# A change to a kernel

A Trainium2 kernel in Tile for eight cores. Each change is traced through the code before it is run; then its result is given, and at the end why.

## The inputs

From the reference program:

~~~python
kernel_name = 'mk_adj_preln_d4_adj_r2_cc2d4e'
~~~

The reference program's inputs, by name, type and shape, before any split over the cores:

~~~text
x: bfloat16 [8, 1024, 128]
adj: bfloat16 [8, 1024, 1024]
L0_gnn_eps: bfloat16 [1]
L0_gnn_W1: bfloat16 [128, 256]
L0_gnn_b1: bfloat16 [256]
L0_gnn_W2: bfloat16 [256, 128]
L0_gnn_b2: bfloat16 [128]
L1_gnn_W: bfloat16 [128, 128]
L1_gnn_b: bfloat16 [128]
L2_gnn_W_q: bfloat16 [128, 128]
L2_gnn_W_k: bfloat16 [128, 128]
L2_gnn_W_v: bfloat16 [128, 128]
L2_gnn_W_e: bfloat16 [8, 1]
L2_gnn_W_o: bfloat16 [128, 128]
L3_gnn_W: bfloat16 [4, 128, 128]
L3_gnn_w1: bfloat16 [4, 128]
L3_gnn_b1: bfloat16 [4]
L3_gnn_w2: bfloat16 [4, 128]
L3_gnn_b2: bfloat16 [4]
L3_gnn_alpha: bfloat16 [4]
L3_gnn_bias: bfloat16 [4, 128]
~~~

## The kernel

This version passes the check below.

~~~python
import concourse.bass as bass
import concourse.tile as tile
from concourse import mybir
from concourse.masks import make_identity
from concourse.kernels.custom_comms.mesh import tile_mesh_allgather_device
F32 = mybir.dt.float32
BF = mybir.dt.bfloat16
ALU = mybir.AluOpType
ACT = mybir.ActivationFunctionType
AX = mybir.AxisListType
P = 128
NT = 8
N = 1024
D = 128
HW = 512
def input_shard_spec():
    core = ("core_a", "core_b", "hbm")
    return {"x": (core, None, None), "adj": (core, None, None)}
def kernel(tc, ins, outs):
    nc = tc.nc
    out = outs[0]
    from contextlib import ExitStack
    with ExitStack() as st:
        cp = st.enter_context(tc.tile_pool(name="const", bufs=1))
        wk = st.enter_context(tc.tile_pool(name="work", bufs=2))
        sm = st.enter_context(tc.tile_pool(name="small", bufs=4))
        ps = st.enter_context(tc.tile_pool(name="psum", bufs=1, space=bass.MemoryType.PSUM))
        ET_ = mybir.EngineType
        body(ExitStack, gather, tc, nc, ins, out, cp, wk, sm, ps, lambda: tc.manual_schedule(engines={ET_.PE, ET_.Activation, ET_.DVE}))
def body(ExitStack, send, tc, nc, ins, out, cp, wk, sm, ps, manual):
    V, S, G, T = nc.vector, nc.scalar, nc.gpsimd, nc.tensor
    def big(dt=F32, shape=None):
        return ps.tile(shape or [P, 1024], dt, name="S", tag="S", bufs=3)
    def small(dt=F32, shape=None, tag=None):
        return ps.tile(shape or [P, 512], dt, name="A", tag="A", bufs=2)
    idb = cp.tile([P, P], BF, name="idb")
    make_identity(nc, idb[:])
    ones = cp.tile([P, P], BF, name="ones")
    G.memset(ones[:], 1.0)
    epsc = cp.tile([P, 1], F32, name="epsc")
    V.memset(epsc[:], 1e-5)
    wrm = cp.tile([P, HW], BF, name="wrm")
    V.memset(wrm[:], 0.001)
    S.preload_act_table_set("natural_log_exp_and_others")
    xb = cp.tile([P, NT, D], BF, name="xb", tag="xb")
    xin = ins["x"][0].rearrange("(a p b) d -> p a b d", a=2, p=P, b=4)
    adj = ins["adj"][0].rearrange("(a p b) m -> a b p m", a=2, p=P, b=4)
    adjN = cp.tile([P, NT, N], BF, name="adjN", tag="adjN")
    W1 = cp.tile([P, 256], BF, name="W1")
    W2 = cp.tile([P, 2, D], BF, name="W2")
    L1W = cp.tile([P, D], BF, name="L1W")
    Wqkvo = cp.tile([P, 4, D], BF, name="Wqkvo")
    W3 = cp.tile([P, 4, D], BF, name="W3")
    sv = cp.tile([P, 23], BF, name="sv")
    b2 = cp.tile([P, D], BF, name="b2")
    l1b = cp.tile([P, D], BF, name="l1b")
    biasb = cp.tile([P, 512], BF, name="biasb")
    w12 = cp.tile([P, 2, 4], BF, name="w12")
    def ld(o, i):
        nc.sync.dma_start(out=o, in_=i)
    def lda(t):
        ld(adjN[:, t, :], adj[t // 4, t % 4])
    ld(xb[:].rearrange("p (a b) d -> p a b d", a=2), xin)
    lda(0)
    ld(sv[:, 0:1], ins["L0_gnn_eps"][:].partition_broadcast(P))
    lda(1)
    ld(sv[:, 1:3], ins["L0_gnn_b1"].rearrange("(k p) -> p k", p=P))
    lda(2)
    ld(b2[:], ins["L0_gnn_b2"][:].partition_broadcast(P))
    lda(3)
    ld(W1[:], ins["L0_gnn_W1"][:, :])
    lda(4)
    ld(W2[:], ins["L0_gnn_W2"].rearrange("(k p) d -> p k d", p=P))
    lda(5)
    lda(6)
    lda(7)
    ld(L1W[:], ins["L1_gnn_W"][:, :])
    for i, nm in enumerate(("q", "k", "v", "o")):
        ld(Wqkvo[:, i, :], ins["L2_gnn_W_" + nm][:, :])
    ld(l1b[:], ins["L1_gnn_b"][:].partition_broadcast(P))
    ld(sv[:, 3:11], ins["L2_gnn_W_e"].rearrange("h o -> (h o)").partition_broadcast(P))
    ld(sv[:, 11:15], ins["L3_gnn_alpha"][:].partition_broadcast(P))
    b12 = cp.tile([P, 8], BF, name="b12")
    G.memset(b12[:], 0.0)
    ld(b12[0:1, 0:4], ins["L3_gnn_b1"].rearrange("(o h) -> o h", o=1))
    ld(b12[1:2, 0:4], ins["L3_gnn_b2"].rearrange("(o h) -> o h", o=1))
    ld(W3[:], ins["L3_gnn_W"].rearrange("h f o -> f h o"))
    ld(w12[:, 0, :], ins["L3_gnn_w1"].rearrange("h o -> o h"))
    ld(w12[:, 1, :], ins["L3_gnn_w2"].rearrange("h o -> o h"))
    ld(biasb[:], ins["L3_gnn_bias"].rearrange("h o -> (h o)").partition_broadcast(P))
    xs = cp.tile([P, NT, D], F32, name="xs")
    def ln_bn1(src, t0, nt):
        bss = []
        for t in range(t0, t0 + nt):
            bs = sm.tile([P, 6], F32, name="bs", bufs=9)
            V.bn_stats(out=bs[:], in_=src[:, t, :])
            bss.append(bs)
        return bss
    def ln_ag(bss):
        mv = sm.tile([P, NT, 2], F32, name="mv")
        for k in range(len(bss)):
            V.bn_aggr(out=mv[:, k, :], in_=bss[k][:])
        return mv
    def ln_bn(src, t0, nt):
        return ln_ag(ln_bn1(src, t0, nt))
    def ln_rs(mv, nt):
        lnv = sm.tile([P, NT], F32, name="lnv")
        S.activation(lnv[:, :nt], mv[:, :nt, 1], ACT.Ln, bias=epsc[:])
        rs = sm.tile([P, NT], F32, name="rs")
        S.activation(rs[:, :nt], lnv[:, :nt], ACT.Exp, scale=-0.5)
        return rs
    def ln_nm(mv, rs, t0, nt, extra=None):
        if extra is not None:
            V.tensor_tensor(rs[:, :nt], rs[:, :nt], extra[:, t0:t0 + nt], op=ALU.mult)
        nm = sm.tile([P, NT], F32, name="nm")
        V.scalar_tensor_tensor(nm[:, :nt], mv[:, :nt, 0], -1.0, rs[:, :nt], op0=ALU.mult, op1=ALU.mult)
        return nm
    def ln_apply(dst, src, t0, nt, rs, nm, nact=2):
        ys = []
        for k in range(nt):
            t = t0 + k
            if k < nact:
                S.activation(dst[:, t, 0:D], src[:, t, :], ACT.Relu, bias=nm[:, k:k + 1], scale=rs[:, k:k + 1])
            else:
                y = sm.tile([P, D], F32, name="lny")
                V.tensor_scalar(y[:], src[:, t, :], rs[:, k:k + 1], nm[:, k:k + 1], op0=ALU.mult, op1=ALU.add)
                ys.append((t, y))
        for t, y in ys:
            V.tensor_scalar(dst[:, t, 0:D], y[:], 0.0, None, op0=ALU.max)
    h0 = cp.tile([P, NT, D], BF, name="h0", tag="hA")
    adjT = cp.tile([P, NT, N], BF, name="adjT")
    svf = cp.tile([P, 23], F32, name="svf")
    eps1, we, al = svf[:, 0:1], svf[:, 3:11], svf[:, 11:15]
    b1 = svf[:, 1:3]
    epsI = cp.tile([P, P], BF, name="epsI")
    weI = cp.tile([P, 8, P], BF, name="weI")
    wT = cp.tile([P, 5, D], BF, name="wT")
    o1 = cp.tile([P, 2, N], BF, name="o1", tag="zp")
    h1 = cp.tile([P, NT, D], BF, name="h1")
    h0T = cp.tile([P, N], BF, name="h0T", tag="h0T")
    deg = cp.tile([P, NT], F32, name="deg")
    dpos = cp.tile([P, NT], F32, name="dpos")
    dinv = cp.tile([P, NT], F32, name="dinv")
    amax = cp.tile([P, NT], BF, name="amax")
    G.tensor_copy(out=svf[:, 0:3], in_=sv[:, 0:3])
    G.tensor_tensor(xs[:], xb[:], b2[:].unsqueeze(1).to_broadcast([P, NT, D]), op=ALU.add)
    def colblk(a, t, b):
        return a[:, t, :].rearrange("p (a q b) -> p a b q", a=2, q=P, b=4)[:, b // 4, b % 4, :]
    def Tst(t):
        pt = small(BF, [P, NT, P])
        for b in range(NT):
            T.transpose(pt[:, b, :], colblk(adjN, t, b), idb[:])
        return pt
    def Tev(t, pt):
        if t % 2 == 0:
            S.copy(out=adjT[:, :, t * P:(t + 1) * P], in_=pt[:])
        else:
            V.tensor_copy(out=adjT[:, :, t * P:(t + 1) * P], in_=pt[:])
    pag = big()
    pdb = big(F32, [P, 2, 512])
    pcc = big(F32, [P, NT, D])
    def Ast(c):
        c0 = c * 256
        pa = pag[:, c0:c0 + 256]
        for m in range(NT):
            T.matmul(pa, lhsT=h0[:, m, :], rhs=adjT[:, m, c0:c0 + 256], start=(m == 0), stop=(m == NT - 1))
            if m < 2:
                T.matmul(pag[:, c0 + m * P:c0 + (m + 1) * P], lhsT=h0[:, 2 * c + m, :], rhs=epsI[:], start=False, stop=False, skip_group_check=True)
    def Aev(c):
        c0 = c * 256
        S.copy(out=h0T[:, c0:c0 + 256], in_=pag[:, c0:c0 + 256])
    def Dmm(c):
        for t in (2 * c, 2 * c + 1):
            for m in range(NT):
                T.matmul(pdb[:, 0, t:t + 1], lhsT=adjT[:, m, t * P:(t + 1) * P], rhs=ones[:, 0:1], start=(m == 0), stop=(m == NT - 1))
    def Dst():
        V.tensor_scalar(deg[:], pdb[:, 0, 0:NT], 1.0, None, op0=ALU.add)
        V.tensor_scalar(dpos[:], deg[:], 0.0, None, op0=ALU.is_gt)
        V.tensor_scalar(dinv[:], deg[:], 1e-18, None, op0=ALU.max)
        S.activation(dinv[:], dinv[:], ACT.Ln)
        S.activation(dinv[:], dinv[:], ACT.Exp, scale=-0.5)
    def Dfin():
        V.tensor_tensor(dinv[:], dinv[:], dpos[:], op=ALU.mult)
    def Bst(c):
        c0 = c * 256
        pa = pdb[:, 1, :].rearrange("p (k n) -> p k n", k=2)
        for k in range(2):
            T.matmul(pa[:, k, :], lhsT=W1[:, k * P:(k + 1) * P], rhs=h0T[:, c0:c0 + 256], start=True, stop=True)
        S.activation(o1[:, 0, c0:c0 + 256], pa[:, 0, :], ACT.Relu, bias=b1[:, 0:1])
        V.tensor_scalar(o1[:, 1, c0:c0 + 256], pa[:, 1, :], b1[:, 1:2], 0.0, op0=ALU.add, op1=ALU.max)
    def Cst(c):
        cs = slice(2 * c, 2 * c + 2)
        for t in (2 * c, 2 * c + 1):
            for k in range(2):
                T.matmul(pcc[:, t, :], lhsT=o1[:, k, t * P:(t + 1) * P], rhs=W2[:, k, :], start=(k == 0), stop=(k == 1))
        V.tensor_tensor(xs[:, cs, :], xs[:, cs, :], pcc[:, cs, :], op=ALU.add)
    def Mx(t):
        m1 = wk.tile([P, 512], BF, name="m1")
        V.tensor_tensor(m1[:], adjN[:, t, 0:512], adjN[:, t, 512:1024], op=ALU.max)
        m2 = wk.tile([P, 256], BF, name="m2")
        V.tensor_tensor(m2[:], m1[:, 0:256], m1[:, 256:512], op=ALU.max)
        V.reduce_max(amax[:, t:t + 1], m2[:], axis=AX.X)
    qkw = cp.tile([P, 2, 2, 4, 32], BF, name="qkw")
    G.memset(qkw[:], 0.0)
    wTr = wT[:].rearrange("p w (g h d) -> p w g h d", g=2, h=4)
    a1T = cp.tile([P, N], BF, name="a1T", tag="aggT")
    h2 = cp.tile([P, NT, D], BF, name="h2", tag="hA")
    h2T = cp.tile([P, N], BF, name="h2T")
    qk = cp.tile([P, 2, 2, N], BF, name="qk", tag="qk")
    vx = cp.tile([P, NT, 8, 17], BF, name="vx")
    maskT = cp.tile([P, NT, N], BF, name="maskT")
    def mask(j):
        V.tensor_scalar(maskT[:, j, :], adjT[:, j, :], 0.0, None, op0=ALU.not_equal)
    def warm(n, ps_):
        for _ in range(n):
            T.matmul(ps_, lhsT=wrm[:, 0:P], rhs=wrm[:], start=True, stop=True)
    def early():
        warm(8, pdb[:, 1, :])
        p0 = Tst(0)
        p1 = Tst(1)
        m0 = ln_bn(xb, 0, 4)
        s0 = ln_rs(m0, 4)
        m1 = ln_bn(xb, 4, 4)
        n0 = ln_nm(m0, s0, 0, 4)
        ln_apply(h0, xb, 0, 4, s0, n0)
        s1 = ln_rs(m1, 4)
        warm(2, pdb[:, 1, :])
        Tev(0, p0)
        n1 = ln_nm(m1, s1, 4, 4)
        Tev(1, p1)
        ln_apply(h0, xb, 4, 4, s1, n1)
        p2 = Tst(2)
        p3 = Tst(3)
        V.scalar_tensor_tensor(epsI[:], idb[:], eps1, idb[:], op0=ALU.mult, op1=ALU.add)
        Tev(2, p2)
        Tev(3, p3)
        Ast(0)
        p4 = Tst(4)
        Aev(0)
        p5 = Tst(5)
        Tev(4, p4)
        Tev(5, p5)
        Bst(0)
        Ast(1)
        p6 = Tst(6)
        Aev(1)
        Cst(0)
        p7 = Tst(7)
        Tev(6, p6)
        Tev(7, p7)
        Bst(1)
        bA = ln_bn1(xs, 0, 2)
        Ast(2)
        Aev(2)
        Cst(1)
        Dmm(0)
        Bst(2)
        bA += ln_bn1(xs, 2, 2)
        Ast(3)
        Aev(3)
        Dmm(1)
        Cst(2)
        Bst(3)
        Dmm(2)
        Dmm(3)
        bB = ln_bn1(xs, 4, 2)
        Dst()
        mA = ln_ag(bA)
        sA = ln_rs(mA, 4)
        Dfin()
        Cst(3)
        nA = ln_nm(mA, sA, 0, 4, dinv)
        pw = small(BF, [P, NT, P])
        T.transpose(pw[:, 4, :], L1W[:], idb[:])
        for i in range(4):
            T.transpose(pw[:, i, :], Wqkvo[:, i, :], idb[:])
        warm(5, pdb[:, 1, :])
        ln_apply(h1, xs, 0, 4, sA, nA, 3)
        bB += ln_bn1(xs, 6, 2)
        mB = ln_ag(bB)
        sB = ln_rs(mB, 4)
        S.copy(out=wT[:], in_=pw[:, 0:5, :])
        pa1 = big()
        def agg1(m):
            for nh in range(2):
                T.matmul(pa1[:, nh * HW:(nh + 1) * HW], lhsT=h1[:, m, :], rhs=adjT[:, m, nh * HW:(nh + 1) * HW], start=(m == 0), stop=(m == NT - 1))
            if m < 7:
                T.matmul(pa1[:, m * P:(m + 1) * P], lhsT=h1[:, m, :], rhs=idb[:], start=False, stop=False, skip_group_check=True)
            if m == 6:
                T.matmul(pa1[:, 7 * P:8 * P], lhsT=h1[:, 7, :], rhs=idb[:], start=False, stop=False, skip_group_check=True)
        for m in range(4):
            agg1(m)
        nB = ln_nm(mB, sB, 4, 4, dinv)
        ln_apply(h1, xs, 4, 4, sB, nB)
        for m in range(4, NT):
            agg1(m)
        V.tensor_scalar(qkw[:, 0, :, :, 0:16], wTr[:, 0], 0.25, None, op0=ALU.mult)
        V.tensor_copy(out=qkw[:, 1, :, :, 0:16], in_=wTr[:, 1])
        for j in range(5):
            mask(j)
        Mx(0)
        V.tensor_copy(out=a1T[:, 0:HW], in_=pa1[:, 0:HW])
        S.copy(out=a1T[:, HW:N], in_=pa1[:, HW:N])
        pl1 = big(F32, [P, NT, D])
        def W1st(hf):
            for t in range(hf * 4, hf * 4 + 4):
                T.matmul(pl1[:, t, :], lhsT=a1T[:, t * P:(t + 1) * P], rhs=wT[:, 4, :], start=True, stop=True)
        def l1t(hf, a, b, tmp=None):
            t0 = hf * 4
            if tmp is None:
                tmp = wk.tile([P, 4, D], F32, name="l1tmp", bufs=1)
            for t in range(t0 + a, t0 + b):
                V.scalar_tensor_tensor(tmp[:, t - t0, :], pl1[:, t, :], dinv[:, t:t + 1], l1b[:], op0=ALU.mult, op1=ALU.add)
            return tmp
        def l1x(hf, tmp):
            hs = slice(hf * 4, hf * 4 + 4)
            V.scalar_tensor_tensor(xs[:, hs, :], tmp[:], 0.0, xs[:, hs, :], op0=ALU.max, op1=ALU.add)
        W1st(0)
        t0_ = l1t(0, 0, 4)
        W1st(1)
        l1x(0, t0_)
        mA = ln_bn(xs, 0, 4)
        sA = ln_rs(mA, 4)
        warm(8, pdb[:, 1, :])
        t1_ = l1t(1, 0, 2)
        nA = ln_nm(mA, sA, 0, 4)
        ln_apply(h2, xs, 0, 4, sA, nA, 2)
        l1t(1, 2, 4, t1_)
        transpose_rows(h2T, h2, 0, 4)
        l1x(1, t1_)
        mB = ln_bn(xs, 4, 4)
        qkst(0, 0)
        sB = ln_rs(mB, 4)
        vst(0)
        nB = ln_nm(mB, sB, 4, 4)
        ln_apply(h2, xs, 4, 4, sB, nB, 2)
    G.tensor_copy(out=svf[:, 3:15], in_=sv[:, 3:15])
    for h in range(8):
        G.tensor_scalar(weI[:, h, :], idb[:], we[:, h:h + 1], None, op0=ALU.mult)
    G.memset(vx[:, :, :, 16:17], 1.0)
    def transpose_rows(dst, src, t0, nt, act=False):
        pt = small(BF, [P, NT, P])
        for t in range(t0, t0 + nt):
            T.transpose(pt[:, t - t0, :], src[:, t, 0:D], idb[:])
        (S.copy if act else V.tensor_copy)(out=dst[:, t0 * P:(t0 + nt) * P], in_=pt[:, :nt, :].rearrange("p a b -> p (a b)"))
    def qkst(hf, g, ws_=(0, 1)):
        sl = slice(hf * HW, (hf + 1) * HW)
        for w in ws_:
            pa = small()
            T.matmul(pa[:], lhsT=qkw[:, w, g].rearrange("p h d -> p (h d)"), rhs=h2T[:, sl], start=True, stop=True)
            if w == 0:
                V.tensor_copy(out=qk[:, g, 0, sl], in_=pa[:])
            else:
                S.copy(out=qk[:, g, 1, sl], in_=pa[:])
    def vst(hf):
        pa = small(F32, [P, 4, 8, 16])
        for q in range(4):
            t = hf * 4 + q
            T.matmul(pa[:, q].rearrange("p h d -> p (h d)"), lhsT=h2T[:, t * P:(t + 1) * P], rhs=wT[:, 2, :], start=True, stop=True)
        V.tensor_copy(out=vx[:, hf * 4:hf * 4 + 4, :, 0:16], in_=pa[:])
    amd = cp.tile([P, NT, P], BF, name="amd", tag="zm")
    amB = cp.tile([P, N], BF, name="amB", tag="h0T")
    dfT = cp.tile([P, NT, N], BF, name="dfT", tag="adjN")
    MT = cp.tile([P, NT, N], BF, name="MT")
    ET = cp.tile([P, NT, N], BF, name="ET")
    W3T = cp.tile([P, 4, D], BF, name="W3T")
    ww1 = cp.tile([P, 4, P], BF, name="ww1")
    ww1f = cp.tile([P, 4], F32, name="ww1f")
    ww2 = cp.tile([P, 8], BF, name="ww2")
    rcA = cp.tile([P, 4, 16], F32, name="rcA")
    okf = cp.tile([P, 2, 4, 8], BF, name="okf")
    okr = cp.tile([P, 2, 4, 16], BF, name="okr")
    flag = cp.tile([P, 1], mybir.dt.int32, name="flag")
    fsq = cp.tile([P, 2, 4, 8], F32, name="fsq")
    w3s = cp.tile([P, 4, D], BF, name="w3s")
    w3a = cp.tile([P, 4, D], BF, name="w3a")
    oma = cp.tile([P, 4], F32, name="oma")
    i4 = cp.tile([P, 4, P], BF, name="i4")
    G.tensor_copy(out=i4[:], in_=idb[:].unsqueeze(1).to_broadcast([P, 4, P]))
    row0 = cp.tile([P, P], BF, name="row0")
    G.memset(row0[:], 0.0)
    G.memset(row0[0:1, :], 1.0)
    qI = cp.tile([P, P], BF, name="qI")
    h3 = cp.tile([P, NT, D + 1], BF, name="h3")
    G.memset(h3[:, :, D:D + 1], 1.0)
    h3T = cp.tile([P, N], BF, name="h3T")
    fts = cp.tile([P, NT, 4, D + 1], BF, name="fts")
    rB = cp.tile([P, 4, N], BF, name="rB")
    tj = cp.tile([P, NT, 4], F32, name="tj")
    vj = cp.tile([P, NT, 4], F32, name="vj")
    def w3prep1():
        pw = small(BF, [P, NT, P])
        for h in range(4):
            T.transpose(pw[:, h, :], W3[:, h, :], idb[:])
        V.tensor_copy(out=W3T[:], in_=pw[:, 0:4, :])
    def w3prep2():
        pf = small(F32, [P, 2, 4])
        for w in range(2):
            for h in range(4):
                T.matmul(pf[:, w, h:h + 1], lhsT=W3T[:, h, :], rhs=w12[:, w, h:h + 1], start=True, stop=True)
        V.tensor_copy(out=ww1f[:], in_=pf[:, 0, :])
        V.tensor_copy(out=ww2[:, 0:4], in_=pf[:, 1, :])
        V.tensor_copy(out=ww2[:, 4:8], in_=pf[:, 0, :])
        G.tensor_copy(out=ww1[:], in_=ww1f[:].unsqueeze(2).to_broadcast([P, 4, P]))
    def w3prep3():
        V.tensor_scalar(oma[:], al, -1.0, 1.0, op0=ALU.mult, op1=ALU.add)
        for h in range(4):
            V.tensor_scalar(w3s[:, h, :], W3[:, h, :], oma[:, h:h + 1], None, op0=ALU.mult)
    def w3prep4():
        for h in range(4):
            V.tensor_scalar(w3a[:, h, :], W3[:, h, :], al[:, h:h + 1], None, op0=ALU.mult)
        V.tensor_scalar(qI[:], idb[:], 0.25, None, op0=ALU.mult)
    def amx1():
        G.tensor_copy(out=amd[:], in_=amax[:].unsqueeze(2).to_broadcast([P, NT, P]))
    def amx2(hf):
        pm = small()
        for t in range(4):
            T.matmul(pm[:, t * P:(t + 1) * P], lhsT=amd[:, hf * 4 + t, :], rhs=idb[:], start=True, stop=True)
        V.tensor_copy(out=amB[:, hf * HW:(hf + 1) * HW], in_=pm[:])
    def dft(j):
        G.tensor_tensor(dfT[:, j, :], adjT[:, j, :], amB[:], op=ALU.subtract)
    def mtq(j):
        S.activation(MT[:, j, 0:HW], dfT[:, j, 0:HW], ACT.Exp, scale=1e9)
    fill = {}
    def at(step, f):
        fill.setdefault(step, []).append(f)
    at(0, lambda: transpose_rows(h2T, h2, 4, 4, act=True))
    at(1, lambda: qkst(1, 0, (1,)))
    at(2, lambda: vst(1))
    at(1, lambda: mask(5))
    at(2, lambda: (mask(6), mask(7)))
    at(3, lambda: qkst(0, 1, (0,)))
    at(4, lambda: qkst(0, 1, (1,)))
    at(6, lambda: qkst(1, 1, (1,)))
    at(8, lambda: qkst(1, 0, (0,)))
    at(10, lambda: qkst(1, 1, (0,)))
    for i, st_ in enumerate((3, 4, 5, 7, 9, 11, 13)):
        at(st_, lambda t=1 + i: Mx(t))
    at(7, w3prep1)
    at(9, w3prep2)
    at(9, w3prep3)
    at(12, w3prep4)
    at(14, amx1)
    at(16, lambda: amx2(0))
    at(17, lambda: (amx2(1), [dft(j) for j in range(NT)]))
    for j in range(4):
        at(22 + j, lambda j=j: mtq(j))
    for i in range(5):
        at(27 + i, lambda i=i: prework(i // 2, i % 2, True))
    def epilogue(ih, att):
        t0 = ih * 4
        last = ih == 1
        ts = slice(t0, t0 + 4)
        cs = slice(t0 * P, (t0 + 4) * P)
        pt = small(BF, [P, NT, P])
        for q in range(4):
            T.transpose(pt[:, q, :], att[:, q, :], idb[:])
        yield
        aT = wk.tile([P, 4, P], BF, name="aT", bufs=1)
        V.tensor_copy(out=aT[:], in_=pt[:, 0:4, :])
        yield
        po = small(F32, [P, 4, D])
        for q in range(4):
            T.matmul(po[:, q, :], lhsT=aT[:, q, :], rhs=wT[:, 3, :], start=True, stop=True)
        yield
        V.tensor_tensor(xs[:, ts, :], xs[:, ts, :], po[:], op=ALU.add)
        yield
        mv = ln_bn(xs, t0, 4)
        yield
        yield
        rs = ln_rs(mv, 4)
        yield
        nm = ln_nm(mv, rs, t0, 4)
        ln_apply(h3, xs, t0, 4, rs, nm, 2 if last else 0)
        G.tensor_scalar(xs[:, ts, :], xs[:, ts, :], -1.0, None, op0=ALU.add)
        yield
        pt = small(BF, [P, NT, P])
        for q in range(4):
            T.transpose(pt[:, q, :], h3[:, t0 + q, 0:D], idb[:])
        yield
        V.tensor_copy(out=h3T[:, cs], in_=pt[:, 0:4, :].rearrange("p a b -> p (a b)"))
        yield
        pf2 = small(F32, [P, 4, 8])
        for q in range(4):
            T.matmul(pf2[:, q, :], lhsT=h3T[:, (t0 + q) * P:(t0 + q + 1) * P], rhs=ww2[:], start=True, stop=False)
            T.matmul(pf2[:, q, :], lhsT=ones[:], rhs=b12[:], start=False, stop=True)
        if last:
            prb = [big(F32, [P, 2, 512]) for _ in range(2)]
            for h in range(4):
                T.matmul(prb[h // 2][:, h % 2, :], lhsT=ww1[:, h, :], rhs=h3T[:, cs], start=True, stop=True)
        yield
        S.activation(vj[:, ts, :], pf2[:, :, 0:4], ACT.Exp, scale=0.2)
        S.activation(tj[:, ts, :], pf2[:, :, 0:4], ACT.Exp, scale=0.8)
        V.tensor_copy(out=fsq[:, ih], in_=pf2[:])
        V.tensor_copy(out=fts[:, ts, :, D:D + 1], in_=vj[:, ts, :].unsqueeze(3))
        yield
        if last:
            pfb = [big(F32, [P, 2, 512])]
        for h in range(4):
            if not last:
                pp = small(F32, [P, 512])
                T.matmul(pp[:], lhsT=ww1[:, h, :], rhs=h3T[:, cs], start=True, stop=True)
                yield
                S.activation(rB[:, h, cs], pp[:], ACT.Exp, scale=0.8)
                yield
        for q in range(4):
            t = t0 + q
            if last:
                if q == 2:
                    yield
                    S.activation(rB[:, 0:2, cs], prb[0][:], ACT.Exp, scale=0.8)
                    S.activation(rB[:, 2:4, cs], prb[1][:], ACT.Exp, scale=0.8)
                    yield
                    pfb.append(big(F32, [P, 2, 512]))
                pp = pfb[q // 2][:, q % 2, :]
            else:
                pt_ = small(F32, [P, 512])
                pp = pt_[:]
            T.matmul(pp, lhsT=h3T[:, t * P:(t + 1) * P], rhs=w3a[:].rearrange("p h d -> p (h d)"), start=True, stop=True)
            if not last:
                yield
                V.tensor_tensor(fts[:, t, :, 0:D], pp.rearrange("p (h d) -> p h d", h=4), vj[:, t, :].unsqueeze(2).to_broadcast([P, 4, D]), op=ALU.mult)
                yield
        if last:
            yield
            for q in range(4):
                V.tensor_tensor(fts[:, t0 + q, :, 0:D], pfb[q // 2][:, q % 2, :].rearrange("p (h d) -> p h d", h=4), vj[:, t0 + q, :].unsqueeze(2).to_broadcast([P, 4, D]), op=ALU.mult)
            yield
    def unit_u(ih, h, jp):
        isl = slice(ih * HW, (ih + 1) * HW)
        u = wk.tile([P, 2, 512], BF, name="u", tag="e", bufs=4)
        for k in range(2):
            V.tensor_scalar(u[:, k, :], rB[:, h, isl], tj[:, jp * 2 + k, h:h + 1], 1.0, op0=ALU.mult, op1=ALU.max)
        return u
    def unit_w(ih, jp, u, name, tag, bufs, pool=False):
        isl = slice(ih * HW, (ih + 1) * HW)
        w = wk.tile([P, 2, 512], BF, name=name, tag=tag, bufs=bufs)
        (G if pool else V).tensor_tensor(w[:], u[:], MT[:, jp * 2:jp * 2 + 2, isl], op=ALU.mult)
        return w
    pre = {}
    def prework(h, jp, pool=False):
        pre[h, jp] = unit_w(0, jp, unit_u(0, h, jp), "wa", "wa", 8, pool)
    ysave = nc.dram_tensor("ysave", [P, 4 * D], BF)
    mst = ExitStack()
    if True:
        mst.enter_context(manual())
        early()
        xsave = nc.dram_tensor("xsave", [P, NT * D], F32)
        nc.sync.dma_start(out=xsave[:, :], in_=xs[:].rearrange("p t d -> p (t d)"))
        pends = []
        epi = None
        cur = {}
        def flush_av():
            ih, g, j, ws = pends.pop(0)
            if j == 0:
                cur["pA"] = small(F32, [P, 4, 4, 17])
                if g == 0:
                    cur["att"] = wk.tile([P, 4, D], BF, name="att", bufs=1)
            pA, att = cur["pA"], cur["att"]
            for hh in range(4):
                for it in range(4):
                    T.matmul(pA[:, it, hh, :], lhsT=ws[hh // 2][:, hh % 2, it * P:(it + 1) * P], rhs=vx[:, j, g * 4 + hh, :], start=(j == 0 and hh == 0 and it == 0), stop=(j == NT - 1), skip_group_check=True)
            return (ih, g, pA, att) if j == NT - 1 else None
        def normalise(ih, g, pA, att):
            rc = rcA[:, ih * 2 + g, :].rearrange("p (a h o) -> p a h o", a=4, o=1)
            V.reciprocal(rc, pA[:, :, :, 16:17])
            V.tensor_tensor(att[:, :, g * 64:(g + 1) * 64].rearrange("p a (h d) -> p a h d", h=4), pA[:, :, :, 0:16], rc.to_broadcast([P, 4, 4, 16]), op=ALU.mult)
        step = 0
        s6 = [big(F32, [P, 2, 512]) for _ in range(3)]
        def bank(n):
            n %= 6
            return s6[n // 2][:, n % 2, :]
        for ih in range(2):
            isl = slice(ih * HW, (ih + 1) * HW)
            for g in range(2):
                for j in range(NT):
                    prs = [bank(4 * step + hh) for hh in range(4)]
                    for hh in range(4):
                        T.matmul(prs[hh], lhsT=weI[:, g * 4 + hh, :], rhs=adjT[:, j, isl], start=True, stop=False)
                    for hh in range(4):
                        r = 32 * hh
                        T.matmul(prs[hh], lhsT=qk[r:r + 32, g, 1, j * P:(j + 1) * P], rhs=qk[r:r + 32, g, 0, isl], start=False, stop=True, tile_position=(r, 0))
                    done = flush_av() if len(pends) == 2 else None
                    if epi is not None:
                        next(epi, None)
                    ws = []
                    for pr in range(2):
                        e = wk.tile([P, 2, 512], BF, name="e", tag="e", bufs=4)
                        for k in range(2):
                            S.activation(e[:, k, :], prs[pr * 2 + k], ACT.Exp)
                        w = wk.tile([P, 2, 512], BF, name="w", tag="w", bufs=6)
                        V.tensor_tensor(w[:], e[:], maskT[:, j, isl].unsqueeze(1).to_broadcast([P, 2, 512]), op=ALU.mult)
                        ws.append(w)
                    pends.append((ih, g, j, ws))
                    if epi is not None and next(epi, 1) == 1:
                        epi = None
                    if done:
                        normalise(*done)
                        if done[1] == 1:
                            epi = epilogue(done[0], done[3])
                            cur["skip"] = True
                    for f in fill.get(step, []):
                        f()
                    if cur.pop("skip", False):
                        pass
                    step += 1
                    if done and done[1] == 1:
                        first = epi
                        def lead(gen):
                            yield
                            yield from gen
                        epi = lead(first)
        flush_av()
        for _ in epi or ():
            pass
        normalise(*flush_av())
        epi = epilogue(1, cur["att"])
        def mt(j):
            sl_ = slice(0, N) if j >= 4 else slice(HW, N)
            S.activation(MT[:, j, sl_], dfT[:, j, sl_], ACT.Exp, scale=1e9)
        todo = [(h, jp) for h in range(4) for jp in range(2)][5:]
        next(epi)
        for j in range(6):
            mt(j)
        next(epi)
        next(epi)
        wps = big(F32, [P, 2, 512])
        warm(8, wps[:, 0, :])
        u0 = unit_u(0, *todo[0])
        next(epi)
        next(epi)
        next(epi)
        next(epi)
        pre[todo[0]] = unit_w(0, todo[0][1], u0, "wa", "wa", 8)
        next(epi)
        next(epi)
        u1 = unit_u(0, *todo[1])
        next(epi)
        next(epi)
        pre[todo[1]] = unit_w(0, todo[1][1], u1, "wa", "wa", 8)
        next(epi)
        u2 = unit_u(0, *todo[2])
        pre[todo[2]] = unit_w(0, todo[2][1], u2, "wa", "wa", 8)
        next(epi)
        next(epi)
        mt(6)
        mt(7)
        for _ in epi:
            pass
        base = cp.tile([P, NT, 4, D], BF, name="base", tag="qk")
        gs = {}
        GT = cp.tile([P, N], BF, name="GT", tag="aggT")
        yb = cp.tile([P, NT, D], BF, name="yb", tag="xb")
        off = [0, 129, 512, 641]
        for j in range(NT):
            S.activation(ET[:, j, :], dfT[:, j, :], ACT.Exp)
        def view4(pz):
            return pz[:].rearrange("p (b f) -> p b f", b=2)[:, :, 0:258].rearrange("p b (q f) -> p b q f", q=2)
        def g1(ih):
            pg = big()
            gs["pg", ih] = pg
            for j in range(NT):
                for q in range(4):
                    t = ih * 4 + q
                    T.matmul(pg[:, off[q]:off[q] + 129], lhsT=ET[:, j, t * P:(t + 1) * P], rhs=h3[:, j, :], start=(j == 0 and q in (0, 2)), stop=(j == NT - 1), skip_group_check=True)
        def g2(ih):
            pg = gs["pg", ih]
            rg = sm.tile([P, 2, 2, 1], F32, name="rg")
            V.reciprocal(rg[:], view4(pg)[:, :, :, 128:129])
            gn = wk.tile([P, 4, D], BF, name="gn", bufs=1)
            V.tensor_tensor(gn[:].rearrange("p (b q) d -> p b q d", b=2), view4(pg)[:, :, :, 0:128], rg[:].to_broadcast([P, 2, 2, 128]), op=ALU.mult)
            gs["gn", ih] = gn
        def g3(ih):
            pt = small(BF, [P, NT, P])
            for q in range(4):
                T.transpose(pt[:, q, :], gs["gn", ih][:, q, :], idb[:])
            S.copy(out=GT[:, ih * HW:(ih + 1) * HW], in_=pt[:, 0:4, :].rearrange("p a b -> p (a b)"))
        def g4(ih, q):
            t = ih * 4 + q
            pb = small()
            T.matmul(pb[:], lhsT=GT[:, t * P:(t + 1) * P], rhs=w3s[:].rearrange("p h d -> p (h d)"), start=True, stop=False)
            T.matmul(pb[:], lhsT=row0[:], rhs=biasb[:], start=False, stop=False)
            T.matmul(pb[:], lhsT=h3T[:, t * P:(t + 1) * P], rhs=i4[:].rearrange("p h d -> p (h d)"), start=False, stop=True)
            S.copy(out=base[:, t].rearrange("p h d -> p (h d)"), in_=pb[:])
        zps = {}
        gd = {}
        def chk1():
            G.tensor_tensor(fsq[:], fsq[:], fsq[:], op=ALU.mult)
            G.tensor_scalar(okf[:], fsq[:], 784.0, None, op0=ALU.is_le)
            G.tensor_scalar(okr[:, 0], rcA[:], 1e30, None, op0=ALU.is_le)
            G.tensor_scalar(okr[:, 1], rcA[:], 1e-30, None, op0=ALU.is_ge)
        def chk2():
            pf = small(F32, [P, 256])
            T.matmul(pf[:, 0:64], lhsT=ones[:], rhs=okf[:].rearrange("p a q c -> p (a q c)"), start=True, stop=True)
            T.matmul(pf[:, 64:192], lhsT=ones[:], rhs=okr[:].rearrange("p a q c -> p (a q c)"), start=True, stop=True)
            gd["pf"] = pf
        def chk3():
            tot = sm.tile([P, 1], F32, name="tot")
            V.reduce_sum(tot[0:1, :], gd["pf"][0:1, 0:192], axis=AX.X)
            V.tensor_copy(out=flag[0:1, :], in_=tot[0:1, :])
        def fin1(ih, h):
            pz = zps["pz", ih, h]
            sc = sm.tile([P, 2, 2, 1], F32, name="sc")
            V.reciprocal(sc[:], view4(pz)[:, :, :, 128:129])
            zs = wk.tile([P, 4, D], BF, name="zs", bufs=3)
            for q in range(4):
                S.activation(zs[:, q, :], pz[:, off[q]:off[q] + 128], ACT.Copy, scale=sc[:, q // 2, q % 2, :])
            zps["zs", ih, h] = zs
        def fin2(ih, h):
            z = wk.tile([P, 4, D], BF, name="z")
            V.tensor_tensor(z[:], zps["zs", ih, h][:], base[:, ih * 4:ih * 4 + 4, h, :], op=ALU.add)
            ez = wk.tile([P, 4, D], BF, name="ez")
            S.activation(ez[:], z[:], ACT.Exp)
            zps["z", ih, h], zps["ez", ih, h] = z, ez
        def fin3(ih, h):
            if h == 0:
                zps["p"] = cp.tile([P, 4, 4, D], BF, name="zp", tag="zp", bufs=1)
                zps["m"] = cp.tile([P, 4, 4, D], BF, name="zm", tag="zm", bufs=1)
                zps["y"] = small()
            zp, zm, py = zps["p"], zps["m"], zps["y"]
            V.tensor_scalar(zp[:, h], zps["z", ih, h][:], 0.0, None, op0=ALU.max)
            V.tensor_scalar(zm[:, h], zps["ez", ih, h][:], 1.0, None, op0=ALU.min)
            T.matmul(py[:], lhsT=qI[:], rhs=zp[:, h].rearrange("p q d -> p (q d)"), start=(h == 0), stop=False)
            T.matmul(py[:], lhsT=qI[:], rhs=zm[:, h].rearrange("p q d -> p (q d)"), start=False, stop=(h == 3))
            if h == 3:
                V.tensor_tensor(yb[:, ih * 4:ih * 4 + 4, :], xs[:, ih * 4:ih * 4 + 4, :], py[:].rearrange("p (q d) -> p q d", q=4), op=ALU.add)
        cnt = {}
        def main1(ih, h, jp):
            if (ih, h) not in cnt:
                cnt[ih, h] = 0
                zps["pz", ih, h] = big()
            n_ = cnt[ih, h]
            cnt[ih, h] += 1
            pz = zps["pz", ih, h]
            w = W[ih, h, jp]
            for k in range(2):
                j = jp * 2 + k
                for q in range(4):
                    T.matmul(pz[:, off[q]:off[q] + 129], lhsT=w[:, k, q * P:(q + 1) * P], rhs=fts[:, j, h, :], start=(n_ == 0 and k == 0 and q in (0, 2)), stop=(n_ == 3 and k == 1), skip_group_check=True)
        def slow():
            aN = dfT
            for t in range(NT):
                nc.sync.dma_start(out=aN[:, t, :], in_=adj[t // 4, t % 4])
            nc.sync.dma_start(out=xs[:].rearrange("p t d -> p (t d)"), in_=xsave[:, :])
            qs_ = base[:].rearrange("p t h d -> p (t h d)").rearrange("p (g w n) -> p g w n", g=2, w=2)
            for g in range(2):
                for w in range(2):
                    for hf in range(2):
                        sl = slice(hf * HW, (hf + 1) * HW)
                        pa = small()
                        T.matmul(pa[:], lhsT=qkw[:, w, g].rearrange("p h d -> p (h d)"), rhs=h2T[:, sl], start=True, stop=True)
                        V.tensor_copy(out=qs_[:, g, w, sl], in_=pa[:])
            ap_, es, eT, xt = rB[:, 0, :], rB[:, 1, :], rB[:, 2, :], rB[:, 3, :]
            scb = MT[:].rearrange("p t n -> p (t n)").bitcast(F32).rearrange("p (q n) -> p q n", q=4)
            bd = scb[:, 3, :]
            turn = [0]
            att = h2
            def scol():
                turn[0] += 1
                return scb[:, turn[0] % 2, :]
            def soft_av(sc, rhs, m):
                mx = sm.tile([P, 1], F32, name="mx")
                V.reduce_max(mx[:], sc, axis=AX.X)
                V.tensor_scalar(mx[:], mx[:], -1.0, None, op0=ALU.mult)
                ef = es
                ssum = sm.tile([P, 1], F32, name="ssum")
                S.activation(ef, sc, ACT.Exp, bias=mx[:], accum_out=ssum[:])
                V.reciprocal(ssum[:], ssum[:])
                pt = small(BF, [P, NT, P])
                for j in range(NT):
                    T.transpose(pt[:, j, :], ef[:, j * P:(j + 1) * P], idb[:])
                V.tensor_copy(out=eT, in_=pt[:].rearrange("p a b -> p (a b)"))
                po = small()
                for j in range(NT):
                    T.matmul(po[:, 0:m], lhsT=eT[:, j * P:(j + 1) * P], rhs=rhs(j), start=(j == 0), stop=(j == NT - 1))
                return po, ssum
            def natural(t):
                V.tensor_copy(out=ap_.rearrange("p (a b q) -> p a b q", a=2, b=4), in_=aN[:, t, :].rearrange("p (a q b) -> p a b q", a=2, q=P, b=4))
            for t in range(NT):
                natural(t)
                V.tensor_scalar(bd, ap_, 0.0, -1e30, op0=ALU.is_equal, op1=ALU.mult)
                for h in range(8):
                    g, r = h // 4, 32 * (h % 4)
                    sc = scol()
                    for hf in range(2):
                        hs = slice(hf * HW, (hf + 1) * HW)
                        pss = small()
                        T.matmul(pss[:], lhsT=qs_[r:r + 32, g, 0, t * P:(t + 1) * P], rhs=qs_[r:r + 32, g, 1, hs], start=True, stop=True, tile_position=(r, 0))
                        V.scalar_tensor_tensor(sc[:, hs], ap_[:, hs], we[:, h:h + 1], pss[:], op0=ALU.mult, op1=ALU.add)
                    V.tensor_tensor(sc, sc, bd, op=ALU.add)
                    po, rc = soft_av(sc, lambda j: vx[:, j, h, 0:16], 16)
                    V.tensor_scalar(att[:, t, h * 16:(h + 1) * 16], po[:, 0:16], rc[:], None, op0=ALU.mult)
            for hf in range(2):
                ts = slice(hf * 4, hf * 4 + 4)
                pt = small(BF, [P, NT, P])
                for q in range(4):
                    T.transpose(pt[:, q, :], att[:, hf * 4 + q, :], idb[:])
                aT = xt[:, 0:HW].rearrange("p (q d) -> p q d", q=4)
                V.tensor_copy(out=aT, in_=pt[:, 0:4, :])
                po = small(F32, [P, 4, D])
                for q in range(4):
                    T.matmul(po[:, q, :], lhsT=aT[:, q, :], rhs=wT[:, 3, :], start=True, stop=True)
                V.tensor_tensor(xs[:, ts, :], xs[:, ts, :], po[:], op=ALU.add)
                mv = ln_bn(xs, hf * 4, 4)
                rs = ln_rs(mv, 4)
                nm = ln_nm(mv, rs, hf * 4, 4)
                ln_apply(h3, xs, hf * 4, 4, rs, nm, 4)
                V.tensor_scalar(xs[:, ts, :], xs[:, ts, :], -1.0, None, op0=ALU.add)
                pt = small(BF, [P, NT, P])
                for q in range(4):
                    T.transpose(pt[:, q, :], h3[:, hf * 4 + q, 0:D], idb[:])
                V.tensor_copy(out=h3T[:, hf * HW:(hf + 1) * HW], in_=pt[:, 0:4, :].rearrange("p a b -> p (a b)"))
            f1c = sm.tile([P, NT, 4], F32, name="f1c", bufs=1)
            pf = small(F32, [P, NT, 4])
            for t in range(NT):
                T.matmul(pf[:, t, :], lhsT=h3T[:, t * P:(t + 1) * P], rhs=ww2[:, 4:8], start=True, stop=False)
                T.matmul(pf[:, t, :], lhsT=ones[:], rhs=b12[:, 0:4], start=False, stop=True)
            V.tensor_copy(out=f1c[:], in_=pf[:])
            w2r = ww1
            V.tensor_copy(out=w2r[:], in_=ww2[:, 0:4].unsqueeze(2).to_broadcast([P, 4, P]))
            amf = sm.tile([P, NT], F32, name="amf", bufs=1)
            V.tensor_copy(out=amf[:], in_=amax[:])
            for t in range(NT):
                pa = small()
                T.matmul(pa[:], lhsT=h3T[:, t * P:(t + 1) * P], rhs=w3a[:].rearrange("p h d -> p (h d)"), start=True, stop=True)
                V.tensor_copy(out=fts[:, t, :, 0:D], in_=pa[:].rearrange("p (h d) -> p h d", h=4))
            for t in range(NT):
                pg = small()
                for j in range(NT):
                    T.matmul(pg[:, 0:129], lhsT=ET[:, j, t * P:(t + 1) * P], rhs=h3[:, j, :], start=(j == 0), stop=(j == NT - 1))
                rg = sm.tile([P, 1], F32, name="ssum")
                V.reciprocal(rg[:], pg[:, 128:129])
                V.tensor_scalar(xt[:, 0:D], pg[:, 0:D], rg[:], None, op0=ALU.mult)
                pt = small(BF, [P, NT, P])
                T.transpose(pt[:, 0, :], xt[:, 0:D], idb[:])
                V.tensor_copy(out=GT[:, t * P:(t + 1) * P], in_=pt[:, 0, :])
                g4(t // 4, t % 4)
            for t in range(NT):
                natural(t)
                V.tensor_scalar(bd, ap_, amf[:, t:t + 1], 1e9, op0=ALU.subtract, op1=ALU.mult)
                ya = scb[:, 2, 0:D]
                for h in range(4):
                    sc = scol()
                    for hf in range(2):
                        hs = slice(hf * HW, (hf + 1) * HW)
                        pss = small()
                        T.matmul(pss[:], lhsT=w2r[:, h, :], rhs=h3T[:, hs], start=True, stop=True)
                        V.tensor_scalar(sc[:, hs], pss[:], f1c[:, t, h:h + 1], None, op0=ALU.add)
                    V.scalar_tensor_tensor(sc, sc, 0.2, sc, op0=ALU.mult, op1=ALU.max)
                    V.tensor_tensor(sc, sc, bd, op=ALU.add)
                    po, rc = soft_av(sc, lambda j: fts[:, j, h, 0:D], D)
                    z = sm.tile([P, D], F32, name="zsl", tag="lny")
                    V.scalar_tensor_tensor(z[:], po[:, 0:D], rc[:], base[:, t, h, :], op0=ALU.mult, op1=ALU.add)
                    z2 = sm.tile([P, D], F32, name="z2", tag="lny")
                    V.tensor_scalar(z2[:], z[:], 0.0, None, op0=ALU.min)
                    S.activation(z2[:], z2[:], ACT.Exp)
                    V.scalar_tensor_tensor(z[:], z[:], 0.0, z2[:], op0=ALU.max, op1=ALU.add)
                    V.scalar_tensor_tensor(ya, z[:], 0.25, ya if h else xs[:, t, :], op0=ALU.mult, op1=ALU.add)
                V.tensor_copy(out=yb[:, t, :], in_=ya)
            V.memset(MT[:], 1.0)
            V.memset(rB[:], 1.0)
            nc.sync.dma_start(out=ysave[:, :], in_=yb[:, 4:8, :].rearrange("p t d -> p (t d)"))
        W = {(0, h, jp): pre[h, jp] for h in range(4) for jp in range(2)}
        U0 = [(0, 1, 2, 1), (0, 0, 2, 0), (0, 0, 3, 0), (0, 1, 3, 0), (0, 3, 2, 1), (0, 2, 2, 0), (0, 2, 3, 0), (0, 3, 3, 0)]
        U1 = [(0, 0, 1), (0, 1, 0), (1, 0, 1), (0, 2, 0), (0, 3, 0), (2, 0, 1), (1, 1, 0), (3, 0, 1), (1, 2, 0), (1, 3, 0), (2, 1, 0), (2, 2, 0), (2, 3, 0), (3, 1, 0), (3, 2, 0), (3, 3, 0)]
        units = U0 + [(1,) + u_ for u_ in U1]
        ev = {}
        def at3(pos, f, *a_):
            ev.setdefault(pos, []).append(lambda: f(*a_))
        at3(1, main1, 0, 0, 0)
        at3(1, main1, 0, 0, 1)
        at3(2, main1, 0, 0, 2)
        at3(3, main1, 0, 0, 3)
        at3(3, main1, 0, 1, 0)
        at3(3, main1, 0, 1, 1)
        at3(4, main1, 0, 1, 3)
        at3(4, main1, 0, 1, 2)
        at3(5, fin1, 0, 0)
        at3(5, g1, 0)
        at3(2, chk1)
        at3(6, chk2)
        at3(7, chk3)
        at3(6, fin1, 0, 1)
        at3(6, main1, 0, 2, 0)
        at3(6, main1, 0, 2, 1)
        at3(6, main1, 0, 2, 2)
        at3(7, g2, 0)
        at3(7, main1, 0, 2, 3)
        at3(8, main1, 0, 3, 0)
        at3(8, main1, 0, 3, 1)
        at3(8, g3, 0)
        at3(9, fin1, 0, 2)
        at3(9, main1, 0, 3, 3)
        at3(9, main1, 0, 3, 2)
        for q in range(4):
            at3(9, g4, 0, q)
        at3(10, g1, 1)
        at3(11, fin2, 0, 0)
        at3(11, fin1, 0, 3)
        at3(12, fin3, 0, 0)
        at3(12, fin2, 0, 1)
        at3(12, g2, 1)
        at3(13, fin3, 0, 1)
        at3(13, fin2, 0, 2)
        at3(13, g3, 1)
        at3(14, fin3, 0, 2)
        at3(14, fin2, 0, 3)
        at3(15, fin3, 0, 3)
        for q in range(4):
            at3(15 + q // 2, g4, 1, q)
        p0 = len(U0)
        last_pos = {}
        for i, (h, jp, pool) in enumerate(U1):
            p_ = p0 + i + 1
            if not pool:
                at3(p_, main1, 1, h, jp)
                last_pos[h] = p_
        for h in range(4):
            p_ = last_pos[h]
            at3(p_, main1, 1, h, 0)
            d_ = 2 if h < 3 else 1
            at3(p_ + d_, fin1, 1, h)
            at3(p_ + d_ + 1 + (h < 3), fin2, 1, h)
            at3(p_ + d_ + 2 + (h < 3), fin3, 1, h)
        pu = None
        n = 0
        while n < len(units) or pu is not None or ev:
            if n < len(units):
                u_ = units[n]
                nu = (u_, unit_u(*u_[:3]))
            else:
                nu = None
            if pu is not None:
                (ih, h, jp, pool), u = pu
                W[ih, h, jp] = unit_w(ih, jp, u, "wb", "wa", 8, True) if pool and ih else unit_w(ih, jp, u, "w3", "w", 6, bool(pool))
            pu = nu
            for f in ev.pop(n, []):
                f()
            if n == 16:
                mst.close()
                good = nc.values_load(flag[0:1, 0:1], min_val=0, max_val=24576)
                with tc.If(good != 24576, preferred_fallthrough_block=False):
                    slow()
                every = cp.tile([P, 2, 8, 4 * D], BF, name="every", tag="adjN")
                send(tc, nc, out, yb, every, 0)
                mst.enter_context(manual())
            n += 1
    mst.close()
    with tc.If(good != 24576, preferred_fallthrough_block=False):
        nc.sync.dma_start(out=yb[:, 4:8, :].rearrange("p t d -> p (t d)"), in_=ysave[:, :])
    send(tc, nc, out, yb, every, 1)
def gather(tc, nc, out, yb, every, a):
    with tc.collective(replica_groups=[list(range(8))], shared_outs=[every[:, a]], sems=1) as cc:
        inc = cc.remote_dma_broadcast_einops(every[:, a], yb[:, a * 4:a * 4 + 4, :].rearrange("p t d -> p (t d)"), remote_sem=cc.sems[0], repeat="R P F -> S P R F")
        cc.wait_inc(cc.sems[0], inc, acquire=[every[:, a]])
    ov = out.rearrange("r (a p b) d -> a p r (b d)", a=2, p=P, b=4)
    for r in range(2):
        nc.sync.dma_start(out=ov[a][:, r * 4:r * 4 + 4], in_=every[:, a, r * 4:r * 4 + 4])
~~~

## The check

Each version is built for the chip and then run in the instruction-level simulator with its race detector on. The run must end, and the outputs must be finite and agree with the reference within bounds. A version can fail by a data race, a semaphore race, a deadlock, NaN or inf, wrong values, a read of memory that it has not written, or a refusal by the build. The simulator fills memory that was never written with NaN and refuses most reads of bytes that still belong to an earlier tile. Tile gives a tile its slot at its first write; tiles of one tag take their slots in the order in which the code first writes them, while other ready work may be reordered; a deadlock over slots is found when the kernel is built. The race detector takes semaphore waits and drains, with what follows from them, as order. Queue order serves between TensorE's matmuls and transposes, except in the row-tile case below; on another engine it does not order a compute instruction's write after an earlier compute instruction's read, whatever the distance. It also counts as data races, when nothing orders them, two engines on one PSUM bank and 32-partition quadrant, reads included; two matmuls from different row tiles of one tiling mode into one bank and quadrant; and two Pool instructions in which different Q7 cores both read or both write the same 16 partitions, the cores being counted from each operand's start partition. A wait on an engine's compute instruction covers its earlier compute instructions. Most reads of SBUF or PSUM bytes last written under another tensor's name are refused, padding included.

## Change 1, to the kernel above

~~~diff
--- before.py
+++ after.py
@@ -13,6 +13,7 @@
 N = 1024
 D = 128
 HW = 512
+YA = 514
 def input_shard_spec():
     core = ("core_a", "core_b", "hbm")
     return {"x": (core, None, None), "adj": (core, None, None)}
@@ -540,7 +541,6 @@
     pre = {}
     def prework(h, jp, pool=False):
         pre[h, jp] = unit_w(0, jp, unit_u(0, h, jp), "wa", "wa", 8, pool)
-    ysave = nc.dram_tensor("ysave", [P, 4 * D], BF)
     mst = ExitStack()
     if True:
         mst.enter_context(manual())
@@ -650,7 +650,8 @@
         base = cp.tile([P, NT, 4, D], BF, name="base", tag="qk")
         gs = {}
         GT = cp.tile([P, N], BF, name="GT", tag="aggT")
-        yb = cp.tile([P, NT, D], BF, name="yb", tag="xb")
+        yb = cp.tile([P, 2, YA], BF, name="yb", tag="xb")
+        G.memset(yb[:, 0, 4 * D:YA], 0.0)
         off = [0, 129, 512, 641]
         for j in range(NT):
             S.activation(ET[:, j, :], dfT[:, j, :], ACT.Exp)
@@ -697,7 +698,7 @@
         def chk3():
             tot = sm.tile([P, 1], F32, name="tot")
             V.reduce_sum(tot[0:1, :], gd["pf"][0:1, 0:192], axis=AX.X)
-            V.tensor_copy(out=flag[0:1, :], in_=tot[0:1, :])
+            V.tensor_scalar(yb[0:1, 0, 4 * D:4 * D + 1], tot[0:1, :], 24576.0, None, op0=ALU.is_equal)
         def fin1(ih, h):
             pz = zps["pz", ih, h]
             sc = sm.tile([P, 2, 2, 1], F32, name="sc")
@@ -723,7 +724,7 @@
             T.matmul(py[:], lhsT=qI[:], rhs=zp[:, h].rearrange("p q d -> p (q d)"), start=(h == 0), stop=False)
             T.matmul(py[:], lhsT=qI[:], rhs=zm[:, h].rearrange("p q d -> p (q d)"), start=False, stop=(h == 3))
             if h == 3:
-                V.tensor_tensor(yb[:, ih * 4:ih * 4 + 4, :], xs[:, ih * 4:ih * 4 + 4, :], py[:].rearrange("p (q d) -> p q d", q=4), op=ALU.add)
+                V.tensor_tensor(yb[:, ih, 0:4 * D].rearrange("p (q d) -> p q d", q=4), xs[:, ih * 4:ih * 4 + 4, :], py[:].rearrange("p (q d) -> p q d", q=4), op=ALU.add)
         cnt = {}
         def main1(ih, h, jp):
             if (ih, h) not in cnt:
@@ -738,7 +739,7 @@
                 for q in range(4):
                     T.matmul(pz[:, off[q]:off[q] + 129], lhsT=w[:, k, q * P:(q + 1) * P], rhs=fts[:, j, h, :], start=(n_ == 0 and k == 0 and q in (0, 2)), stop=(n_ == 3 and k == 1), skip_group_check=True)
         def slow():
-            aN = dfT
+            aN = maskT
             for t in range(NT):
                 nc.sync.dma_start(out=aN[:, t, :], in_=adj[t // 4, t % 4])
             nc.sync.dma_start(out=xs[:].rearrange("p t d -> p (t d)"), in_=xsave[:, :])
@@ -856,10 +857,7 @@
                     S.activation(z2[:], z2[:], ACT.Exp)
                     V.scalar_tensor_tensor(z[:], z[:], 0.0, z2[:], op0=ALU.max, op1=ALU.add)
                     V.scalar_tensor_tensor(ya, z[:], 0.25, ya if h else xs[:, t, :], op0=ALU.mult, op1=ALU.add)
-                V.tensor_copy(out=yb[:, t, :], in_=ya)
-            V.memset(MT[:], 1.0)
-            V.memset(rB[:], 1.0)
-            nc.sync.dma_start(out=ysave[:, :], in_=yb[:, 4:8, :].rearrange("p t d -> p (t d)"))
+                V.tensor_copy(out=yb[:, t // 4, (t % 4) * D:(t % 4 + 1) * D], in_=ya)
         W = {(0, h, jp): pre[h, jp] for h in range(4) for jp in range(2)}
         U0 = [(0, 1, 2, 1), (0, 0, 2, 0), (0, 0, 3, 0), (0, 1, 3, 0), (0, 3, 2, 1), (0, 2, 2, 0), (0, 2, 3, 0), (0, 3, 3, 0)]
         U1 = [(0, 0, 1), (0, 1, 0), (1, 0, 1), (0, 2, 0), (0, 3, 0), (2, 0, 1), (1, 1, 0), (3, 0, 1), (1, 2, 0), (1, 3, 0), (2, 1, 0), (2, 2, 0), (2, 3, 0), (3, 1, 0), (3, 2, 0), (3, 3, 0)]
@@ -937,22 +935,25 @@
             for f in ev.pop(n, []):
                 f()
             if n == 16:
-                mst.close()
-                good = nc.values_load(flag[0:1, 0:1], min_val=0, max_val=24576)
-                with tc.If(good != 24576, preferred_fallthrough_block=False):
-                    slow()
-                every = cp.tile([P, 2, 8, 4 * D], BF, name="every", tag="adjN")
-                send(tc, nc, out, yb, every, 0)
-                mst.enter_context(manual())
+                every = cp.tile([P, 8, YA + 4 * D], BF, name="every", tag="adjN")
+                eA = every[:].rearrange("p r f -> p (r f)")[:, 0:8 * YA].rearrange("p (r f) -> p r f", r=8)
+                eB = every[:].rearrange("p r f -> p (r f)")[:, 8 * YA:8 * (YA + 4 * D)].rearrange("p (r f) -> p r f", r=8)
+                send(tc, nc, out, yb[:, 0, :], eA, 0)
+            if n == 22:
+                tot = sm.tile([P, 1], F32, name="tot")
+                V.reduce_sum(tot[0:1, :], eA[0:1, :, 4 * D:4 * D + 1].rearrange("p r o -> p (r o)"), axis=AX.X)
+                V.tensor_copy(out=flag[0:1, :], in_=tot[0:1, :])
             n += 1
     mst.close()
-    with tc.If(good != 24576, preferred_fallthrough_block=False):
-        nc.sync.dma_start(out=yb[:, 4:8, :].rearrange("p t d -> p (t d)"), in_=ysave[:, :])
-    send(tc, nc, out, yb, every, 1)
-def gather(tc, nc, out, yb, every, a):
-    with tc.collective(replica_groups=[list(range(8))], shared_outs=[every[:, a]], sems=1) as cc:
-        inc = cc.remote_dma_broadcast_einops(every[:, a], yb[:, a * 4:a * 4 + 4, :].rearrange("p t d -> p (t d)"), remote_sem=cc.sems[0], repeat="R P F -> S P R F")
-        cc.wait_inc(cc.sems[0], inc, acquire=[every[:, a]])
+    good = nc.values_load(flag[0:1, 0:1], min_val=0, max_val=8)
+    with tc.If(good != 8, preferred_fallthrough_block=False):
+        slow()
+        send(tc, nc, out, yb[:, 0, :], eA, 0)
+    send(tc, nc, out, yb[:, 1, 0:4 * D], eB, 1)
+def gather(tc, nc, out, src, dst, a):
+    with tc.collective(replica_groups=[list(range(8))], shared_outs=[dst], sems=1) as cc:
+        inc = cc.remote_dma_broadcast_einops(dst, src, remote_sem=cc.sems[0], repeat="R P F -> S P R F")
+        cc.wait_inc(cc.sems[0], inc, acquire=[dst])
     ov = out.rearrange("r (a p b) d -> a p r (b d)", a=2, p=P, b=4)
     for r in range(2):
-        nc.sync.dma_start(out=ov[a][:, r * 4:r * 4 + 4], in_=every[:, a, r * 4:r * 4 + 4])
+        nc.sync.dma_start(out=ov[a][:, r * 4:r * 4 + 4], in_=dst[:, r * 4:r * 4 + 4, 0:4 * D])
~~~

### Trace

1. The hunks, in order.
   - `YA = 514` is a new constant, and the DRAM tensor `ysave` goes.
   - `yb` becomes `[P, 2, YA]` under tag "xb", with a new `G.memset(yb[:, 0, 4 * D:YA], 0.0)`.
   - `chk3` writes an is_equal result into `yb[0:1, 0, 512:513]` in place of `flag`.
   - `fin3` writes `yb[:, ih, 0:4 * D]`.
   - `slow` uses `maskT` as `aN`, writes `yb[:, t // 4, ...]`, and drops two memsets and the `ysave` DMA.
   - At `n == 16` the manual region stays open, `every` becomes `[P, 8, 1026]` with views `eA` and `eB`, and the first send leaves.
   - At `n == 22` the eight flags are summed into `flag`.
   - After `mst.close()` come one load, one `tc.If` with `slow()` and a second send of `eA`, then the send of `eB`.
   - `gather` takes `src` and `dst`.

2. Shape of the first send. The source `yb[:, 0, :]` is [128, 514], and `eA` is [128, 8, 514]. `every` has 8 × 1026 = 8208 elements per partition. `eA` takes 0 to 4111 and `eB` takes 4112 to 8207, which is 8 × 512 = 4096 elements. The views are disjoint and end exactly at 8208. The output DMA takes `dst[:, r * 4:r * 4 + 4, 0:4 * D]`, [128, 4, 512], against `ov[a][:, r * 4:r * 4 + 4]`, also [128, 4, 512]. Row r of `eA` starts at 514r, so the flag of rank r sits at 514r + 512, which is what `eA[0:1, :, 4 * D:4 * D + 1]` names.

3. Who writes the 514 columns that the send reads? Columns 0 to 511 come from `fin3(0, 3)` at position 15, one full tensor_tensor. Columns 512 and 513 come from the Pool memset on all 128 partitions, and column 512 of partition 0 is overwritten by `chk3` at position 7. Nothing is read unwritten under the name `yb`. The memset is traced before the VectorE write, so Tile has a write-after-write edge to guard. Events of n = 15 and 16 are popped before the `if n == 16` test, so the send is traced after all of these writes.

4. The slot "xb". `yb` is now first written by the memset, where before `chk3` never touched it. The last readers of `xb` are `ln_apply(h0, xb, 4, 4, ...)` and the Pool add that builds `xs`, both in the first phase. The slot is free long before `base` is created, so no cycle over slots arises.

5. The slot "adjN" holds `adjN`, `dfT`, `every`, one buffer. Does anything use `dfT` after `every` is written? `mt`, `mtq` and the `ET` activations read it before the unit loop. The only later user was `aN = dfT` in `slow`, which now runs after `every` exists and would have been a stale use. The new line `aN = maskT` removes it. `maskT` has its own default tag; its last fast readers are the attention multiplies, and `slow` rewrites all eight rows by DMA before `natural` reads.

6. Space, in bytes padded to 32. The const pool adds up so: through `wrm` 1568; `xb`/`yb` 2080; adjN slot 16416; weights W1 to W3 3328; `sv`, `b2`, `l1b`, `biasb`, `w12`, `b12` 1664; `xs` 4096; hA 2048; `adjT` 16384; `svf` to `wT` 3680; zp 4096; `h1` and h0T 4096; degree tiles 128; `qkw` 1024; aggT and `h2T` 4096; qk 8192; `vx` 2176; `maskT` 16384; zm 4096; `MT` and `ET` 32768; `W3T` to `fsq` 3040; `w3s`, `w3a`, `oma`, `i4` 3104; `row0`, `qI` 512; `h3`, `h3T` 4128; `fts` 8256; `rB` 8192; `tj`, `vj` 256. That is 155808. Work: m1/m2 3072, e 8192, w 12288, wa 16384, the rest 12288, giving 52224. Small: about 3776. The sum is 211808 against about 208 KiB, which the Trainium skill's SBUF page gives as usable. The growth is 64 bytes, and about 1 KiB remains.

7. Legality of the new operands. The memset is a Pool write to SBUF. The tensor_scalar reads fp32 `tot` and writes one bf16 element, 0 or 1, both exact. The reduce reads eight bf16 values at a step of 514 elements and writes fp32, then the copy makes int32. All are in SBUF. The rearrange "p r o -> p (r o)" merges a strided r with an o of size 1; the result is one [514, 8] dimension, which is expressible. Whether the builder's merge accepts a size-1 inner dim is not printed.

8. Could the flag be wrong on the good path? `chk2` sums 64 + 128 = 192 columns of 128 ones, 24576, exact in fp32. `is_equal` gives 1.0, eight ranks give 8, and `good != 8` is false. Every rank sums the same eight values, so all ranks take the same branch, and the collective inside the `If` is entered by all or by none.

9. Could VectorE at n = 22 block the gather it waits for? Its wait needs every peer's send, and each send needs only work through n = 16. Pool may sit in the collective meanwhile. The pool units of U1 are U1[0], U1[2], U1[5] and U1[7], unit indices 8, 10, 13 and 15. Unit 15 is multiplied at n = 16, before the `if`. So no later Pool product that VectorE or TensorE needs stands behind the collective in program order. `len(units)` is 24, so n does reach 22.

10. The three sends. Each opens its own `tc.collective` with `sems=1`. `eA` is read by the out DMAs and the n = 22 reduce; the second send would rewrite it only in the branch, with `shared_outs=[dst]` named. How the ready signals are placed, and whether a collective may sit inside a `tc.If` or an open manual region, is left out of the printed lines. The manual region lists only PE, Activation and DVE.

11. Moving `slow` to the end: does it lose an input? It restores `xs` from `xsave`, rebuilds the query/key product from `h2T` and `qkw`, and needs `wT`, `vx`, `ET`, `ww2`, `w3a`, `amax`, all untagged or not reused. `MT`, `rB`, `base` have no fast reader left, so the two removed memsets guarded only the old second half. `yb[:, 1]` is written before `eB` leaves, on either branch, and the `ysave` reload is no longer needed.

12. Weighing. The riskiest new access is the VectorE read of `eA` at n = 22, closed by `cc.wait_inc(cc.sems[0], inc, acquire=[dst])`. Next is the early write of `every` over `dfT`, closed by `aN = maskT`. What remains open is builder acceptance: a collective in a conditional, and the strided merge. No fault follows from the printed lines, so a pass is forecast, with a build refusal as the likeliest alternative.

Verdict before the run: it passes the check (chance of passing: 72 in 100).

### Result

The version passed the check.

## Why change 1 passed

A near version deadlocked:

~~~text
concourse.bass_interp.DeadlockException: Deadlock detected!
Tile every_2657 (needed by I-2659, InstRemoteDMABroadcastHostgenTriggerAnt from kernel.py::954) is waiting for a slot of tag 'adjN' of pool 'const' (bufs=1); all of that tag's slots are held by dfT_199.
If the tiles on a line above must be live at the same time, raise bufs= for their tag or give some of them another tag.
Core 0, ins I-2661, InstRemoteDMABroadcastHostgenTriggerAnt from kernel.py::955 deadlocked waiting for instruction I-2659, InstRemoteDMABroadcastHostgenTriggerAnt from kernel.py::954 to complete in instruction I-2661
[cut]
~~~

From that version to this one:

~~~diff
--- before.py
+++ after.py
@@ -740,5 +740,5 @@
                     T.matmul(pz[:, off[q]:off[q] + 129], lhsT=w[:, k, q * P:(q + 1) * P], rhs=fts[:, j, h, :], start=(n_ == 0 and k == 0 and q in (0, 2)), stop=(n_ == 3 and k == 1), skip_group_check=True)
         def slow():
-            aN = dfT
+            aN = maskT
             for t in range(NT):
                 nc.sync.dma_start(out=aN[:, t, :], in_=adj[t // 4, t % 4])
~~~

It could most easily have broken at the slot "adjN". `every = cp.tile([P, 8, YA + 4 * D], BF, name="every", tag="adjN")` shares one buffer with `dfT`, and for Tile `every` is now first written at n = 16, where `gather` opens its `tc.collective` on `eA` (line 954 in the message). `slow()` has moved after `mst.close()`, later than that write. So no use of `dfT` may depend on that write or on work behind it. The fast path satisfies this: `mtq`, `mt` and the `ET` activations all come before the unit loop. In `slow`, `aN = maskT` satisfies it too. `maskT` has its own tag, and `slow` refills all eight rows by DMA before `natural` reads them.

The near version differs only by `aN = dfT`. There `dfT` stays in use by `slow`, whose `tc.If` waits for `flag`, summed from `eA` at n = 22, so its slot cannot be released before the send that needs it. The message says so: `every_2657`, needed by I-2659, waits for a slot of "adjN" with bufs=1, "all of that tag's slots are held by dfT_199". I-2661 then waits for I-2659.

The rule, from the message and the text of the check: a slot passes on only after the old tile's last use, and a cycle is found while building. In the kernel before the change `aN = dfT` was safe, because `slow()` was traced before `every`.

On a chip. No chip run of this version is shown, and a pass in the simulator leaves that open.

The trace in hindsight. The forecast was right. Step 5 decided it: it found that `aN = dfT` would now follow `every`, and that `aN = maskT` removes this. Its words "would have been a stale use" are false: the near run gives a deadlock at build, since Tile keeps the slot for `dfT`.

Step 9's "Pool may sit in the collective meanwhile" is false for the wait: `cc.wait_inc` by default executes nothing and holds no engine; later accesses to `dst` wait.

Step 6 recounts to 211808 of about 212,800 bytes, about 1,000 left. Steps 7 and 10 left builder questions open: the size-1 merge, a collective inside `tc.If`, one in the open manual region. The pass settles that all three are accepted. Whether the arm with `slow()` executed is not shown.

To carry over. When a fallback block moves behind the first write of a tile that shares a one-buffer tag, and the block's condition depends on that write, check that the block uses no earlier tile of that tag, since such a use keeps the slot and Tile reports a deadlock at build.
